# A change to a kernel

A Trainium2 kernel in raw Bass. Each change is traced through the code before it is run; then its result is given, and at the end why.

## The inputs

The reference program's inputs, by name, type and shape:

~~~text
dense_ctx: float32 [1024, 16]
ids: int32 [1024, 32]
tbl_0: float32 [1250, 64]
tbl_1: float32 [12500, 64]
tbl_2: float32 [12500, 64]
tbl_3: float32 [1250, 64]
tbl_4: float32 [125000, 64]
tbl_5: float32 [1250, 64]
tbl_6: float32 [1000, 64]
tbl_7: float32 [12500, 64]
tbl_8: float32 [12500, 64]
tbl_9: float32 [1250, 64]
tbl_10: float32 [12500, 64]
tbl_11: float32 [1250, 64]
tbl_12: float32 [125000, 64]
tbl_13: float32 [125000, 64]
tbl_14: float32 [1000, 64]
tbl_15: float32 [1000, 64]
tbl_16: float32 [12500, 64]
tbl_17: float32 [1000, 64]
tbl_18: float32 [12500, 64]
tbl_19: float32 [1000, 64]
tbl_20: float32 [12500, 64]
tbl_21: float32 [1000, 64]
tbl_22: float32 [1250, 64]
tbl_23: float32 [1000, 64]
tbl_24: float32 [1250, 64]
tbl_25: float32 [1250, 64]
tbl_26: float32 [1000, 64]
tbl_27: float32 [1000, 64]
tbl_28: float32 [1250, 64]
tbl_29: float32 [1000, 64]
tbl_30: float32 [1000, 64]
tbl_31: float32 [1000, 64]
W_top1: float32 [512, 512]
b_top1: float32 [512]
W_top2: float32 [512, 256]
b_top2: float32 [256]
W_top3: float32 [256, 1]
L0_rec_kernel: float32 [64, 496, 64]
~~~

## The kernel

This version passes the check below.

~~~python
import numpy as np
import concourse.bass as bass
from concourse import mybir
from contextlib import ExitStack
BATCH, FIELDS, EMBED, DENSE = 1024, 32, 64, 16
PAIRS = FIELDS * (FIELDS - 1) // 2
HID1, HID2 = 512, 256
P = 128
BB = 256
BLOCKS = BATCH // BB
SUB = BB // P
TILES = FIELDS // 2
UNITS = [(c, t) for c in range(1, FIELDS) for t in range((c + 1) // 2)]
QUAD = 4
QUADS = len(UNITS) // QUAD
ZGROUPS = 4
SLOTS = QUADS // ZGROUPS
assert len(UNITS) == 256 and SLOTS * 2 == 32
KCHUNK = 8
KCHUNKS = len(UNITS) // KCHUNK
KCOLS = KCHUNK * P
KAHEAD = 5
NAT, HL, MOV, PROD, KST = 4, 4, 4, 4, 4
LEAD = 7
ZLAG = 2
def z_row(n, h):
    q, tile = divmod(n, QUAD)
    group, slot = divmod(q, SLOTS)
    return group, 32 * tile + 2 * slot + h
def last_quad(t):
    return ((t + 1) ** 2 - 1) // QUAD
def first_quad(t):
    return t * t // QUAD if t else -1
SPLIT_AT = [first_quad(t) - LEAD for t in range(TILES)]
REST_AT = [q + 1 for q in SPLIT_AT]
SPREAD_AT = [max(SPLIT_AT[t] + 2, last_quad((t - MOV) % TILES) - (QUADS if t < MOV else 0) + 1) for t in range(TILES)]
assert all(SPREAD_AT[t] <= first_quad(t) for t in range(1, TILES)) and SPREAD_AT == sorted(SPREAD_AT)
assert all(SPREAD_AT[(t - HL) % TILES] - (QUADS if t < HL else 0) < SPLIT_AT[t] for t in range(TILES))
def events(at):
    out = {}
    for t, q in enumerate(at):
        out.setdefault(q % QUADS, []).append((q < 0, t))
    return out
SPLIT, REST, SPREAD = events(SPLIT_AT), events(REST_AT), events(SPREAD_AT)
AHEAD = range(min(SPLIT_AT), 0)
SPARE_ROWS = [z_row(n, 1) for n, (c, t) in enumerate(UNITS) if c == 2 * t + 1]
assert len(SPARE_ROWS) == DENSE
W1_SPLIT = {28: 0, 31: 1, 34: 2, 37: 3}
W2_SPLIT = {40: 0}
Z_SPLIT = {45: 0, 48: 1, 51: 2, 54: 3}
Z_LAST_SPLIT = {58: 0, 60: 1}
def runs(q):
    out = []
    for k in range(QUAD):
        c, t = UNITS[QUAD * q + k]
        if out and UNITS[QUAD * q + k - 1][0] == c:
            out[-1][1] += 1
        else:
            out.append([k, 1, t])
    return out
def tower(nc, ids, tables, kern, dense, w1, b1, w2, b2, w3, out):
    f32, f32r, u32 = mybir.dt.float32, mybir.dt.float32r, mybir.dt.uint32
    ALU, ACT = mybir.AluOpType, mybir.ActivationFunctionType
    with ExitStack() as ctx:
        def sb(name, shape, dt=f32):
            return ctx.enter_context(nc.sbuf_tensor(name, shape, dt))
        def pb(name, shape):
            return ctx.enter_context(nc.psum_tensor(name, shape, f32))
        def sem(name):
            return ctx.enter_context(nc.semaphore(name))
        z_dram = nc.dram_tensor("z_dram", (ZGROUPS, P, BATCH), f32, kind="Internal").ap()
        with nc.sbuf_tensor("k_split", [P, len(UNITS) * P], f32r) as k_split:
            pass
        over, over_bytes = ExitStack(), [0]
        with over:
            def sb2(name, shape, dt=f32):
                over_bytes[0] += 4 * int(np.prod(shape[1:]))
                return (over.enter_context(nc.sbuf_tensor(name, shape, dt)),
                        min(QUADS, -(-over_bytes[0] // (4 * P * QUAD))))
            w1_sb, _ = sb2("w1_sb", [P, ZGROUPS, HID1])
            w2_sb, _ = sb2("w2_sb", [P, HID1 // P, HID2])
            zT, mlp_raw_quads = sb2("zT", [P, ZGROUPS, BATCH])
            w1_hl, _ = sb2("w1_hl", [P, 2, ZGROUPS, HID1], f32r)
            w2_hl, w_quads = sb2("w2_hl", [P, 2, HID1 // P, HID2], f32r)
            z_hl, z_quads = sb2("z_hl", [P, 2, ZGROUPS, BATCH], f32r)
            h1_hl, _ = sb2("h1_hl", [P, 2, HID1 // P, BATCH], f32r)
            h2T, _ = sb2("h2T", [P, HID2 // P, BATCH])
            y_sb, _ = sb2("y_sb", [1, BATCH])
        assert over_bytes[0] <= 4 * P * len(UNITS)
        ctx.enter_context(nc.sbuf_tensor("k_split_space", [P, len(UNITS) * P], f32r))
        rows = sb("rows", [P, 2, TILES, BB])
        nat = sb("nat", [P, NAT, SUB, P])
        hl = sb("hl", [P, HL, 2, BB], f32r)
        mov = sb("mov", [P, MOV, 2, 2, BB], f32r)
        prod = sb("prod", [P, PROD, QUAD, BB])
        z_sb = sb("z_sb", [P, 2, BB])
        ids_sb = sb("ids_sb", [P, BATCH // P * FIELDS], u32)
        ident = sb("ident", [P, P])
        sel = sb("sel", [P, 62])
        w3_sb = sb("w3_sb", [P, HID2 // P])
        b1_sb = sb("b1_sb", [P, HID1 // P])
        b2_sb = sb("b2_sb", [P, HID2 // P])
        def k_raw(s):
            return rows[:, 1, 4 * s:4 * s + 4, :].rearrange("p a b -> p (a b)")
        def h1_raw(n):
            return w1_sb[:, n % 4, :]
        u_ps = [pb(f"u_ps{s}", [P, QUAD, BB]) for s in range(2)]
        t_ps = pb("t_ps", [P, BB])
        z_ps = [pb(f"z_ps{h}", [P, 2, BB]) for h in range(2)]
        ids_in, ident_zero, ident_ready = sem("ids_in"), sem("ident_zero"), sem("ident_ready")
        sel_zero, sel_ready = sem("sel_zero"), sem("sel_ready")
        gathered = [sem(f"gathered{s}") for s in range(NAT)]
        transposed, rows_ready, lo_ready, mov_ready = sem("transposed"), sem("rows_ready"), sem("lo_ready"), sem("mov_ready")
        k_in = [sem(f"k_in{s}") for s in range(KST)]
        k_hi_ready, k_ready = sem("k_hi_ready"), sem("k_ready")
        u_ready, prod_ready, summed = sem("u_ready"), sem("prod_ready"), sem("summed")
        z_out = sem("z_out")
        z_saved = sem("z_saved")
        small_in, w_in, z_back = sem("small_in"), sem("w_in"), sem("z_back")
        z_last_out = sem("z_last_out")
        dense_in = [sem(f"dense_in{n}") for n in range(3)]
        w_hi_ready, w_ready, zs_hi_ready, z_ready = sem("w_hi_ready"), sem("w_ready"), sem("zs_hi_ready"), sem("z_ready")
        h1_ps_ready, h1_relu, h1_hi_ready, h1_ready = sem("h1_ps_ready"), sem("h1_relu"), sem("h1_hi_ready"), sem("h1_ready")
        h2_ps_ready, h2_ready = sem("h2_ps_ready"), sem("h2_ready")
        y_ps_ready, y_ready, stored = sem("y_ps_ready"), sem("y_ready"), sem("stored")
        def over_blocks(eng, body):
            body(0, True, False)
            with eng.Fori(1, BLOCKS - 1) as b:
                body(b, False, False)
            body(BLOCKS - 1, False, True)
        def h_ps(n):
            return u_ps[(n // 2) % 2][:, 2 * (n % 2):2 * (n % 2) + 2, :].rearrange("p a b -> p (a b)")
        block = ctx.enter_context(nc.Block())
        @block.gpsimd
        def _(pool):
            pool.wait_ge(ids_in, 16)
            for T in range(BLOCKS * TILES):
                b, t = divmod(T, TILES)
                if T >= NAT:
                    pool.wait_ge(transposed, T - NAT + 1)
                for f in (2 * t, 2 * t + 1):
                    for s in range(SUB):
                        col = (SUB * b + s) * FIELDS + f
                        pool.indirect_dma_start(
                            nat[:, T % NAT, s, (f % 2) * EMBED:(f % 2 + 1) * EMBED], None, tables[f],
                            bass.IndirectOffsetOnAxis(ids_sb[:, col:col + 1], 0)).then_inc(gathered[T % NAT], 16)
                if T == 0:
                    nc.gpsimd.memset(ident[:], 0.0).then_inc(ident_zero, 1)
                    pool.wait_ge(ident_zero, 1)
                    nc.gpsimd.affine_select(out=ident[:], in_=ident[:], compare_op=ALU.not_equal, fill=1.0, base=0,
                                            pattern=[[-1, P]], channel_multiplier=1).then_inc(ident_ready, 1)
        @block.sync
        def _(sp):
            sp.dma_start(ids_sb[:], ids).then_inc(ids_in, 16)
            for ch in range(KCHUNKS):
                if ch >= KST:
                    sp.wait_ge(k_ready, ch - KST + 1)
                for half in range(2):
                    sp.dma_start(k_raw(ch % KST)[EMBED * half:EMBED * (half + 1), :], kern[ch]).then_inc(k_in[ch % KST], 16)
            sp.dma_start(w3_sb[:], w3).then_inc(small_in, 16)
            sp.dma_start(b1_sb[:], b1).then_inc(small_in, 16)
            sp.dma_start(b2_sb[:], b2).then_inc(small_in, 16)
            done = (BLOCKS - 1) * BB
            sp.wait_ge(u_ready, (BLOCKS - 1) * QUADS + mlp_raw_quads)
            sp.dma_start(w1_sb[:], w1).then_inc(w_in, 16)
            sp.dma_start(w2_sb[:], w2).then_inc(w_in, 16)
            sp.wait_ge(z_saved, 32 * (BLOCKS - 1))
            sp.dma_start(zT[:, :, 0:done], z_dram[:, :, 0:done].rearrange("g p n -> p g n")).then_inc(z_back, 16)
            def dense_rows(groups, cols, landed):
                for k, (g, r) in enumerate(SPARE_ROWS):
                    if g in groups:
                        sp.dma_start(zT[r:r + 1, g, cols], dense[k:k + 1, cols]).then_inc(landed, 16)
            sp.wait_ge(z_back, 16)
            dense_rows((0, 1, 2, 3), slice(0, done), dense_in[0])
            for h in range(2):
                sp.wait_ge(z_last_out, h + 1)
                dense_rows((2 * h, 2 * h + 1), slice(done, BATCH), dense_in[1 + h])
            sp.wait_ge(y_ready, 2)
            sp.dma_start(out, y_sb[:]).then_inc(stored, 16)
            sp.wait_ge(stored, 16)
        @block.scalar
        def _(act):
            def k_round(ch):
                act.wait_ge(k_in[ch % KST], 32 * (ch // KST + 1))
                nc.scalar.activation(k_split[:, ch * KCOLS:(ch + 1) * KCOLS], k_raw(ch % KST), ACT.Copy).then_inc(k_hi_ready, 1)
            def split_tile(b, t):
                first, second = isinstance(b, int) and b == 0, isinstance(b, int) and b == 1
                act.wait_ge(transposed, b * TILES + t + 1)
                nc.scalar.activation(hl[:, t % HL, 0, :], t_ps[:], ACT.Copy)
                if t == 0 and second:
                    act.wait_ge(k_ready, KCHUNKS)
                elif t == 0 and not first:
                    act.wait_ge(prod_ready, (b - 1) * QUADS)
                nc.scalar.activation(rows[:, b % 2, t, :], t_ps[:], ACT.Copy).then_inc(rows_ready, 1)
            def spread_tile(b, t):
                act.wait_ge(lo_ready, b * TILES + t + 1)
                if t >= MOV:
                    act.wait_ge(u_ready, b * QUADS + last_quad(t - MOV) + 1)
                elif not (isinstance(b, int) and b == 0):
                    act.wait_ge(u_ready, (b - 1) * QUADS + last_quad(t - MOV + TILES) + 1)
                for f in range(2):
                    for half in range(2):
                        op = nc.scalar.activation(mov[EMBED * half:EMBED * (half + 1), t % MOV, f],
                                                  hl[EMBED * f:EMBED * (f + 1), t % HL], ACT.Copy)
                op.then_inc(mov_ready, 1)
            def z_evacuate(b, h):
                act.wait_ge(summed, b * QUADS + (h + 1) * (QUADS // 2))
                if not (isinstance(b, int) and b == 0 and h == 0):
                    act.wait_ge(z_saved, 32 * b + 16 * h)
                nc.scalar.activation(z_sb[:], z_ps[h][:], ACT.Copy).then_inc(z_out, 1)
                act.wait_ge(z_out, 2 * b + h + 1)
                act.dma_start(z_dram[2 * h:2 * h + 2, :, bass.ds(b * BB, BB)].rearrange("g p n -> p g n"),
                              z_sb[:]).then_inc(z_saved, 16)
            def z_evacuate_last(h):
                act.wait_ge(summed, (BLOCKS - 1) * QUADS + (h + 1) * (QUADS // 2))
                nc.scalar.activation(zT[:, 2 * h:2 * h + 2, (BLOCKS - 1) * BB:], z_ps[h][:], ACT.Copy).then_inc(z_last_out, 1)
            def mlp_round(q):
                if q in W1_SPLIT:
                    g = W1_SPLIT[q]
                    if g == 0:
                        act.wait_ge(w_in, 32)
                        act.wait_ge(u_ready, (BLOCKS - 1) * QUADS + w_quads)
                    nc.scalar.activation(w1_hl[:, 0, g, :], w1_sb[:, g, :], ACT.Copy).then_inc(w_hi_ready, 1)
                if q in W2_SPLIT:
                    nc.scalar.activation(w2_hl[:, 0], w2_sb[:], ACT.Copy).then_inc(w_hi_ready, 1)
                if q in Z_SPLIT:
                    g = Z_SPLIT[q]
                    if g == 0:
                        act.wait_ge(dense_in[0], 16 * DENSE)
                        act.wait_ge(u_ready, (BLOCKS - 1) * QUADS + z_quads)
                    done = (BLOCKS - 1) * BB
                    nc.scalar.activation(z_hl[:, 0, g, 0:done], zT[:, g, 0:done], ACT.Copy).then_inc(zs_hi_ready, 1)
                if q in Z_LAST_SPLIT:
                    z_last_round(Z_LAST_SPLIT[q])
            def z_last_round(g):
                h = g // 2
                act.wait_ge(dense_in[1 + h], 16 * sum(sg // 2 == h for sg, _ in SPARE_ROWS))
                done = (BLOCKS - 1) * BB
                nc.scalar.activation(z_hl[:, 0, g, done:], zT[:, g, done:], ACT.Copy).then_inc(zs_hi_ready, 1)
            for ch in range(KAHEAD):
                k_round(ch)
            for q in AHEAD:
                for _, t in SPLIT.get(q % QUADS, []):
                    split_tile(0, t)
                for _, t in SPREAD.get(q % QUADS, []):
                    spread_tile(0, t)
            def body(b, first, last):
                ch = KAHEAD
                for q in range(QUADS):
                    if q == ZLAG + 1 and not first:
                        z_evacuate(b - 1, 1)
                    if q == QUADS // 2 + ZLAG + 1:
                        if last:
                            z_evacuate_last(0)
                        else:
                            z_evacuate(b, 0)
                    for nxt, t in SPLIT.get(q, []):
                        if not (nxt and last):
                            split_tile(b + 1 if nxt else b, t)
                    for nxt, t in SPREAD.get(q, []):
                        if not (nxt and last):
                            spread_tile(b + 1 if nxt else b, t)
                    if first and q % 2 == 0 and ch < KCHUNKS:
                        k_round(ch)
                        ch += 1
                    if last:
                        mlp_round(q)
            over_blocks(act, body)
            z_evacuate_last(1)
            act.wait_ge(small_in, 48)
            def h1_out(n):
                m, cols = n % (HID1 // P), slice(n // (HID1 // P) * 512, (n // (HID1 // P) + 1) * 512)
                act.wait_ge(h1_ps_ready, n + 1)
                if n >= 4:
                    act.wait_ge(h1_ready, n - 3)
                nc.scalar.activation(h1_raw(n), h_ps(n), ACT.Relu, bias=b1_sb[:, m:m + 1]).then_inc(h1_relu, 1)
                act.wait_ge(h1_relu, n + 1)
                nc.scalar.activation(h1_hl[:, 0, m, cols], h1_raw(n), ACT.Copy).then_inc(h1_hi_ready, 1)
            h1_out(0)
            for g in (2, 3):
                z_last_round(g)
            for n in range(1, 8):
                h1_out(n)
            n = 8
            for hb in range(2):
                cols = slice(hb * 512, (hb + 1) * 512)
                for m in range(HID2 // P):
                    act.wait_ge(h2_ps_ready, n - 7)
                    nc.scalar.activation(h2T[:, m, cols], h_ps(n), ACT.Relu, bias=b2_sb[:, m:m + 1]).then_inc(h2_ready, 1)
                    n += 1
            for hb in range(2):
                act.wait_ge(y_ps_ready, hb + 1)
                nc.scalar.activation(y_sb[0:1, hb * 512:(hb + 1) * 512], h_ps(n)[0:1, :], ACT.Copy).then_inc(y_ready, 1)
                n += 1
        @block.vector
        def _(dve):
            nc.vector.memset(sel[:], 0.0).then_inc(sel_zero, 1)
            dve.wait_ge(sel_zero, 1)
            nc.vector.memset(sel[0:EMBED, 30:31], 1.0).then_inc(sel_ready, 1)
            nc.vector.memset(sel[EMBED:P, 31:32], 1.0).then_inc(sel_ready, 1)
            def k_rest(ch):
                dve.wait_ge(k_hi_ready, ch + 1)
                upper = k_split[EMBED:P, ch * KCOLS:(ch + 1) * KCOLS]
                nc.vector.tensor_tensor(upper, k_raw(ch % KST)[EMBED:P, :], upper, ALU.subtract).then_inc(k_ready, 1)
            def tile_rest(b, t):
                dve.wait_ge(rows_ready, b * TILES + t + 1)
                nc.vector.tensor_tensor(hl[:, t % HL, 1, :], rows[:, b % 2, t, :], hl[:, t % HL, 0, :],
                                        ALU.subtract).then_inc(lo_ready, 1)
            def mlp_rest(q):
                if q in W1_SPLIT:
                    g = W1_SPLIT[q]
                    dve.wait_ge(w_hi_ready, g + 1)
                    nc.vector.tensor_tensor(w1_hl[:, 1, g, :], w1_sb[:, g, :], w1_hl[:, 0, g, :], ALU.subtract).then_inc(w_ready, 1)
                if q in W2_SPLIT:
                    dve.wait_ge(w_hi_ready, ZGROUPS + 1)
                    nc.vector.tensor_tensor(w2_hl[:, 1], w2_sb[:], w2_hl[:, 0], ALU.subtract).then_inc(w_ready, 1)
                if q in Z_SPLIT:
                    g, done = Z_SPLIT[q], (BLOCKS - 1) * BB
                    dve.wait_ge(zs_hi_ready, g + 1)
                    nc.vector.tensor_tensor(z_hl[:, 1, g, 0:done], zT[:, g, 0:done], z_hl[:, 0, g, 0:done],
                                            ALU.subtract).then_inc(z_ready, 1)
                if q in Z_LAST_SPLIT:
                    z_last_rest(Z_LAST_SPLIT[q])
            def z_last_rest(g):
                done = (BLOCKS - 1) * BB
                dve.wait_ge(zs_hi_ready, ZGROUPS + g + 1)
                nc.vector.tensor_tensor(z_hl[:, 1, g, done:], zT[:, g, done:], z_hl[:, 0, g, done:],
                                        ALU.subtract).then_inc(z_ready, 1)
            for ch in range(KAHEAD):
                k_rest(ch)
            for q in AHEAD:
                for _, t in REST.get(q % QUADS, []):
                    tile_rest(0, t)
            def body(b, first, last):
                ch = KAHEAD
                for q in range(QUADS):
                    for nxt, t in REST.get(q, []):
                        if not (nxt and last):
                            tile_rest(b + 1 if nxt else b, t)
                    if first and q % 2 == 0 and ch < KCHUNKS:
                        k_rest(ch)
                        ch += 1
                    if last:
                        mlp_rest(q)
                    dve.wait_ge(u_ready, b * QUADS + q + 1)
                    if not first or q >= PROD:
                        dve.wait_ge(summed, b * QUADS + q - PROD + 1)
                    for k, count, t in runs(q):
                        op = nc.vector.tensor_tensor(prod[:, q % PROD, k:k + count, :], u_ps[q % 2][:, k:k + count, :],
                                                     rows[:, b % 2, t:t + count, :], ALU.mult)
                    op.then_inc(prod_ready, 1)
            over_blocks(dve, body)
            def h1_rest(n):
                m, cols = n % (HID1 // P), slice(n // (HID1 // P) * 512, (n // (HID1 // P) + 1) * 512)
                dve.wait_ge(h1_hi_ready, n + 1)
                nc.vector.tensor_tensor(h1_hl[:, 1, m, cols], h1_raw(n), h1_hl[:, 0, m, cols], ALU.subtract).then_inc(h1_ready, 1)
            h1_rest(0)
            for g in (2, 3):
                z_last_rest(g)
            for n in range(1, 8):
                h1_rest(n)
        @block.tensor
        def _(pe):
            def transpose(b, t):
                pe.wait_ge(gathered[t % NAT], 64 * (b * (TILES // NAT) + t // NAT + 1))
                if not (isinstance(b, int) and b == 0 and t == 0):
                    pe.wait_ge(rows_ready, b * TILES + t)
                for s in range(SUB):
                    op = nc.tensor.transpose(t_ps[:, s * P:(s + 1) * P], nat[:, t % NAT, s, :], ident[:])
                op.then_inc(transposed, 1)
            def interact(b, q, first):
                if not first or q >= 2:
                    pe.wait_ge(prod_ready, b * QUADS + q - 1)
                if first and q % (KCHUNK // QUAD) == 0:
                    ch = q // (KCHUNK // QUAD)
                    pe.wait_ge(k_ready, ch + 1)
                for k in range(QUAD):
                    n = QUAD * q + k
                    c, t = UNITS[n]
                    ct = c // 2
                    if t == 0:
                        pe.wait_ge(mov_ready, b * TILES + ct + 1)
                    for part in range(2):
                        op = nc.tensor.matmul(u_ps[q % 2][:, k, :], k_split[:, n * P:(n + 1) * P],
                                              mov[:, ct % MOV, c % 2, part, :], start=part == 0, stop=part == 1)
                op.then_inc(u_ready, 1)
            def add_up(b, q):
                group, slot = divmod(q, SLOTS)
                pe.wait_ge(prod_ready, b * QUADS + q + 1)
                if q % (QUADS // 2) == 0 and not (isinstance(b, int) and b == 0):
                    pe.wait_ge(z_out, 2 * (b - 1) + q // (QUADS // 2) + 1)
                for k in range(QUAD):
                    op = nc.tensor.matmul(z_ps[group // 2][32 * k:32 * k + 32, group % 2, :],
                                          sel[:, 30 - 2 * slot:62 - 2 * slot], prod[:, q % PROD, k, :],
                                          start=slot == 0, stop=slot == SLOTS - 1)
                op.then_inc(summed, 1)
            pe.wait_ge(ident_ready, 1)
            pe.wait_ge(sel_ready, 2)
            for q in AHEAD:
                for _, t in SPLIT.get(q % QUADS, []):
                    transpose(0, t)
            def body(b, first, last):
                for q in range(QUADS):
                    for nxt, t in SPLIT.get(q, []):
                        if not (nxt and last):
                            transpose(b + 1 if nxt else b, t)
                    interact(b, q, first)
                    if q >= ZLAG:
                        add_up(b, q - ZLAG)
                    elif not first:
                        add_up(b - 1, q - ZLAG + QUADS)
            over_blocks(pe, body)
            for q in range(QUADS - ZLAG, QUADS):
                add_up(BLOCKS - 1, q)
            def split_product(acc, weights, moving, parts, m, cols):
                for g in range(parts):
                    for x, y in ((0, 0), (1, 0), (0, 1)):
                        op = nc.tensor.matmul(acc, weights[:, x, g, m * P:(m + 1) * P], moving[:, y, g, cols],
                                              start=(g, x, y) == (0, 0, 0), stop=(g, x, y) == (parts - 1, 0, 1))
                return op
            pe.wait_ge(w_ready, ZGROUPS + 1)
            n = 0
            for hb in range(2):
                pe.wait_ge(z_ready, (1 + hb) * ZGROUPS)
                if hb == 0:
                    pe.wait_ge(prod_ready, BLOCKS * QUADS)
                for m in range(HID1 // P):
                    if n >= 4:
                        pe.wait_ge(h1_relu, n - 3)
                    split_product(h_ps(n), w1_hl, z_hl, ZGROUPS, m, slice(hb * 512, (hb + 1) * 512)).then_inc(h1_ps_ready, 1)
                    n += 1
            for hb in range(2):
                pe.wait_ge(h1_ready, 4 * (hb + 1))
                for m in range(HID2 // P):
                    if n < 12:
                        pe.wait_ge(h1_relu, min(8, n - 3))
                    split_product(h_ps(n), w2_hl, h1_hl, HID1 // P, m, slice(hb * 512, (hb + 1) * 512)).then_inc(h2_ps_ready, 1)
                    n += 1
            for hb in range(2):
                cols = slice(hb * 512, (hb + 1) * 512)
                pe.wait_ge(h2_ready, 2 * (hb + 1))
                for g in range(HID2 // P):
                    op = nc.tensor.matmul(h_ps(n)[0:1, :], w3_sb[:, g:g + 1], h2T[:, g, cols],
                                          start=g == 0, stop=g == HID2 // P - 1)
                op.then_inc(y_ps_ready, 1)
                n += 1
def kernel(**inputs):
    import concourse.bacc as bacc
    from concourse.bass_utils import run_bass_kernel_spmd
    nc = bacc.Bacc("TRN2", target_bir_lowering=False, num_devices=1)
    arrays = {}
    def dram(name, a):
        a = np.ascontiguousarray(a)
        arrays[name] = a
        return nc.dram_tensor(name, a.shape, mybir.dt.from_np(a.dtype), kind="ExternalInput").ap()
    k_in = np.asarray(inputs["L0_rec_kernel"])
    w1_in = np.asarray(inputs["W_top1"])
    first = [r * (2 * FIELDS - r - 1) // 2 - r - 1 for r in range(FIELDS)]
    k_units = np.zeros((EMBED, len(UNITS), 2, EMBED), k_in.dtype)
    w1_rows = np.zeros((ZGROUPS, P, HID1), w1_in.dtype)
    spare = 0
    for n, (c, t) in enumerate(UNITS):
        for h in range(2):
            r = 2 * t + h
            if r < c:
                k_units[:, n, h] = k_in[:, first[r] + c]
                w1_rows[z_row(n, h)] = w1_in[first[r] + c]
            else:
                w1_rows[z_row(n, h)] = w1_in[PAIRS + spare]
                spare += 1
    kern = k_units.reshape(EMBED, KCHUNKS, KCOLS).transpose(1, 0, 2)
    ids = np.asarray(inputs["ids"]).reshape(BATCH // P, P, FIELDS).transpose(1, 0, 2).reshape(P, -1).view(np.uint32)
    args = [dram("ids", ids), [dram(f"tbl_{f}", np.asarray(inputs[f"tbl_{f}"])) for f in range(FIELDS)],
            dram("kern", kern), dram("dense", np.asarray(inputs["dense_ctx"]).T),
            dram("w1", w1_rows.transpose(1, 0, 2)), dram("b1", np.asarray(inputs["b_top1"]).reshape(-1, P).T),
            dram("w2", np.asarray(inputs["W_top2"]).reshape(-1, P, HID2).transpose(1, 0, 2)),
            dram("b2", np.asarray(inputs["b_top2"]).reshape(-1, P).T),
            dram("w3", np.asarray(inputs["W_top3"]).reshape(-1, P).T)]
    out = nc.dram_tensor("out", (1, BATCH), mybir.dt.float32, kind="ExternalOutput").ap()
    tower(nc, *args, out)
    r = run_bass_kernel_spmd(nc, [arrays], core_ids=[0])
    return r.results[0]["out"].reshape(BATCH, 1)
~~~

## The check

Each version is built for the chip and then run in the instruction-level simulator with its race detector on. The run must end, and the outputs must be finite and agree with the reference within bounds. A version can fail by a data race, a semaphore race, a deadlock, NaN or inf, wrong values, a read of memory that it has not written, or a refusal by the build. The simulator fills memory that was never written with NaN and refuses most reads of bytes that still belong to an earlier tile. The race detector takes semaphore waits and drains, with what follows from them, as order. Queue order serves between TensorE's matmuls and transposes, except in the row-tile case below; on another engine it does not order a compute instruction's write after an earlier compute instruction's read, whatever the distance. It also counts as data races, when nothing orders them, two engines on one PSUM bank and 32-partition quadrant, reads included; two matmuls from different row tiles of one tiling mode into one bank and quadrant; and two Pool instructions in which different Q7 cores both read or both write the same 16 partitions, the cores being counted from each operand's start partition. A wait on an engine's compute instruction covers its earlier compute instructions. Most reads of SBUF or PSUM bytes last written under another tensor's name are refused, padding included.

## Change 1, to the kernel above

~~~diff
--- before.py
+++ after.py
@@ -45,6 +45,12 @@
 AHEAD = range(min(SPLIT_AT), 0)
 SPARE_ROWS = [z_row(n, 1) for n, (c, t) in enumerate(UNITS) if c == 2 * t + 1]
 assert len(SPARE_ROWS) == DENSE
+POOL_CHUNKS = list(range(KAHEAD, KCHUNKS, 2))
+def lookup_quad(T):
+    return SPLIT_AT[(T - NAT) % TILES] + (T - NAT) // TILES * QUADS
+POOL_REST = {}
+for _ch in POOL_CHUNKS:
+    POOL_REST.setdefault(next(T for T in range(NAT, 2 * TILES) if lookup_quad(T) >= 2 * (_ch - KAHEAD)), []).append(_ch)
 W1_SPLIT = {28: 0, 31: 1, 34: 2, 37: 3}
 W2_SPLIT = {40: 0}
 Z_SPLIT = {45: 0, 48: 1, 51: 2, 54: 3}
@@ -112,7 +118,7 @@
         gathered = [sem(f"gathered{s}") for s in range(NAT)]
         transposed, rows_ready, lo_ready, mov_ready = sem("transposed"), sem("rows_ready"), sem("lo_ready"), sem("mov_ready")
         k_in = [sem(f"k_in{s}") for s in range(KST)]
-        k_hi_ready, k_ready = sem("k_hi_ready"), sem("k_ready")
+        k_hi_ready, k_ready_dve, k_ready_pool = sem("k_hi_ready"), sem("k_ready_dve"), sem("k_ready_pool")
         u_ready, prod_ready, summed = sem("u_ready"), sem("prod_ready"), sem("summed")
         z_out = sem("z_out")
         z_saved = sem("z_saved")
@@ -123,6 +129,15 @@
         h1_ps_ready, h1_relu, h1_hi_ready, h1_ready = sem("h1_ps_ready"), sem("h1_relu"), sem("h1_hi_ready"), sem("h1_ready")
         h2_ps_ready, h2_ready = sem("h2_ps_ready"), sem("h2_ready")
         y_ps_ready, y_ready, stored = sem("y_ps_ready"), sem("y_ready"), sem("stored")
+        def wait_chunk(eng, ch):
+            if ch in POOL_CHUNKS:
+                eng.wait_ge(k_ready_pool, POOL_CHUNKS.index(ch) + 1)
+            else:
+                eng.wait_ge(k_ready_dve, ch + 1 - sum(other < ch for other in POOL_CHUNKS))
+        def k_rest(eng, ch):
+            eng.wait_ge(k_hi_ready, ch + 1)
+            upper = k_split[EMBED:P, ch * KCOLS:(ch + 1) * KCOLS]
+            return eng.tensor_tensor(upper, k_raw(ch % KST)[EMBED:P, :], upper, ALU.subtract)
         def over_blocks(eng, body):
             body(0, True, False)
             with eng.Fori(1, BLOCKS - 1) as b:
@@ -136,6 +151,8 @@
             pool.wait_ge(ids_in, 16)
             for T in range(BLOCKS * TILES):
                 b, t = divmod(T, TILES)
+                for ch in POOL_REST.get(T, []):
+                    k_rest(pool, ch).then_inc(k_ready_pool, 1)
                 if T >= NAT:
                     pool.wait_ge(transposed, T - NAT + 1)
                 for f in (2 * t, 2 * t + 1):
@@ -154,7 +171,7 @@
             sp.dma_start(ids_sb[:], ids).then_inc(ids_in, 16)
             for ch in range(KCHUNKS):
                 if ch >= KST:
-                    sp.wait_ge(k_ready, ch - KST + 1)
+                    wait_chunk(sp, ch - KST)
                 for half in range(2):
                     sp.dma_start(k_raw(ch % KST)[EMBED * half:EMBED * (half + 1), :], kern[ch]).then_inc(k_in[ch % KST], 16)
             sp.dma_start(w3_sb[:], w3).then_inc(small_in, 16)
@@ -188,7 +205,8 @@
                 act.wait_ge(transposed, b * TILES + t + 1)
                 nc.scalar.activation(hl[:, t % HL, 0, :], t_ps[:], ACT.Copy)
                 if t == 0 and second:
-                    act.wait_ge(k_ready, KCHUNKS)
+                    for ch in range(KCHUNKS - 2, KCHUNKS):
+                        wait_chunk(act, ch)
                 elif t == 0 and not first:
                     act.wait_ge(prod_ready, (b - 1) * QUADS)
                 nc.scalar.activation(rows[:, b % 2, t, :], t_ps[:], ACT.Copy).then_inc(rows_ready, 1)
@@ -298,10 +316,6 @@
             dve.wait_ge(sel_zero, 1)
             nc.vector.memset(sel[0:EMBED, 30:31], 1.0).then_inc(sel_ready, 1)
             nc.vector.memset(sel[EMBED:P, 31:32], 1.0).then_inc(sel_ready, 1)
-            def k_rest(ch):
-                dve.wait_ge(k_hi_ready, ch + 1)
-                upper = k_split[EMBED:P, ch * KCOLS:(ch + 1) * KCOLS]
-                nc.vector.tensor_tensor(upper, k_raw(ch % KST)[EMBED:P, :], upper, ALU.subtract).then_inc(k_ready, 1)
             def tile_rest(b, t):
                 dve.wait_ge(rows_ready, b * TILES + t + 1)
                 nc.vector.tensor_tensor(hl[:, t % HL, 1, :], rows[:, b % 2, t, :], hl[:, t % HL, 0, :],
@@ -327,7 +341,7 @@
                 nc.vector.tensor_tensor(z_hl[:, 1, g, done:], zT[:, g, done:], z_hl[:, 0, g, done:],
                                         ALU.subtract).then_inc(z_ready, 1)
             for ch in range(KAHEAD):
-                k_rest(ch)
+                k_rest(dve, ch).then_inc(k_ready_dve, 1)
             for q in AHEAD:
                 for _, t in REST.get(q % QUADS, []):
                     tile_rest(0, t)
@@ -338,7 +352,8 @@
                         if not (nxt and last):
                             tile_rest(b + 1 if nxt else b, t)
                     if first and q % 2 == 0 and ch < KCHUNKS:
-                        k_rest(ch)
+                        if ch not in POOL_CHUNKS:
+                            k_rest(dve, ch).then_inc(k_ready_dve, 1)
                         ch += 1
                     if last:
                         mlp_rest(q)
@@ -373,7 +388,7 @@
                     pe.wait_ge(prod_ready, b * QUADS + q - 1)
                 if first and q % (KCHUNK // QUAD) == 0:
                     ch = q // (KCHUNK // QUAD)
-                    pe.wait_ge(k_ready, ch + 1)
+                    wait_chunk(pe, ch)
                 for k in range(QUAD):
                     n = QUAD * q + k
                     c, t = UNITS[n]
@@ -405,10 +420,12 @@
                         if not (nxt and last):
                             transpose(b + 1 if nxt else b, t)
                     interact(b, q, first)
-                    if q >= ZLAG:
-                        add_up(b, q - ZLAG)
-                    elif not first:
-                        add_up(b - 1, q - ZLAG + QUADS)
+                    if q % 2:
+                        for z in (q - ZLAG - 1, q - ZLAG):
+                            if z >= 0:
+                                add_up(b, z)
+                            elif not first:
+                                add_up(b - 1, z + QUADS)
             over_blocks(pe, body)
             for q in range(QUADS - ZLAG, QUADS):
                 add_up(BLOCKS - 1, q)
~~~

### Trace

**Step 1. Hunks, in order.**
- Constants: `POOL_CHUNKS`, `lookup_quad`, `POOL_REST` assign K chunks to Pool iterations T.
- `k_ready` becomes `k_ready_dve` and `k_ready_pool`.
- `wait_chunk` and a shared `k_rest(eng, ch)` are added. They touch `k_split`, and `k_raw`, which lies in `rows[:, 1]`.
- Pool: `k_rest(pool, ch)` runs before the `transposed` wait of iteration T.
- SP: the slot reuse wait is `wait_chunk(sp, ch - KST)`.
- ACT: before the first write of `rows[:, 1]`, it waits for chunks 30 and 31.
- DVE: the old `k_rest` is removed, chunks 0 to 4 stay, and Pool chunks are skipped in the body while `ch` still advances.
- PE: `interact` waits with `wait_chunk(pe, ch)`.
- PE: `add_up` runs in pairs at odd q. It touches `z_ps`, `prod` and `summed`.

**Step 2. The table.** `first_quad` for t = 0..15 is -1,0,1,2,4,6,9,12,16,20,25,30,36,42,49,56. Therefore `SPLIT_AT` is -8,-7,-6,-5,-3,-1,2,5,9,13,18,23,29,35,42,49. `POOL_CHUNKS` is 5,7,...,31, which is 14 chunks. Chunk 5 needs a lookup of at least 0, giving T=10 (quad 2). Chunks 7, 9, 11, 13 and 15 go to T=11 to 15. Chunks 17 and 19 go to T=16 (quad 29), 21 to T=17, 23 and 25 to T=18, 27 and 29 to T=19. Chunk 31 needs 52 and goes to T=20 (-8+64=56). Every `next` finds a value, and the dictionary order is the chunk order.

**Step 3. Semaphore counts.** DVE increments for 0..4, then 6,8,...,30: 18 in all. `wait_chunk` for 4 gives 5. For 6 it gives 6+1-1=6, the sixth increment. For 30 it gives 31-13=18. Pool chunk 5 waits for 1 and chunk 31 for 14. Each semaphore has one incrementing engine in program order, and each count names its chunk exactly.

**Step 4. Can Pool's new waits deadlock?** Pool chunk ch waits for `k_hi_ready` ch+1, which ACT gives at quad 2(ch-5).
- T=10: tiles 0..9 are gathered. ACT at quad 0 needs tiles up to 5.
- T=16, chunk 19: ACT must reach quad 28. Tiles 0..15 are gathered, and tile 11 (quad 23) is the newest needed.
- T=20, chunk 31: ACT must reach quad 52. Tile 15 at quad 49 is gathered, and tiles 16..19 too.

In general ACT's quad is at most the split quad of tile T-4, while T-1 is gathered already. The reverse direction: chunk 19's load waits for chunk 15, done at T=15. Before T=15, Pool has waited only for `transposed` 11, tile 10 at quad 18, while chunk 15 itself belongs to quad 20. PE needs chunk 15 only at quad 30. Minimal T makes this hold for every chunk: the last tile Pool waited for has a split quad below 2(ch-5). No cycle closes through gathers.

**Step 5. Raw slots.** DMA ch overwrites slot ch%4 after chunk ch-4 is finished. That chunk's subtraction began after `eng.wait_ge(k_hi_ready, ch + 1)`, so ACT's read of both halves is ordered too. DMA 9 waits for Pool count 1 (chunk 5) and DMA 10 for DVE count 6 (chunk 6). No other engine reads those slots.

**Step 6. Overwrite of `rows[:, 1]`.** `split_tile(1, 0)` runs in the first body at quad 56. The last users are chunks 28 and 30 on DVE, 29 and 31 on Pool. Waits of 18 and 14 cover all of them, since a wait on an engine's compute instruction covers its earlier compute instructions. ACT's own reads come through `k_hi_ready`. Chunk 31's Pool work needs only ACT's quad 52, so ACT is not blocked at 56 for ever.

**Step 7. PE reads and later overlays.** PE waits for each chunk at even q in the first body: quad 10 for chunk 5, quad 62 for chunk 31. Later blocks inherit those. The overlay loads of `w1_sb` wait on `u_ready`, which follows PE's waits on both semaphores. Did any reader lean on the old `k_ready` for something else? Take ACT's reuse of `hl`: tile 4 overwrites tile 0 in slot 0. `transpose` waits for `rows_ready` 4, after spread 0 at quad -6, and ACT waits for `transposed`. That chain contains no K semaphore.

**Step 8. Pool legality and cores.** The operands are SBUF, fp32 and fp32r, all starting at partition 64; no PSUM. Subtraction is elementwise, which the Trainium skill allows on GpSimd, only slower. It does not say how GpSimd treats an fp32r output; the same shape and types ran on DVE. Counted from the operand start, core 0 handles 64 to 79 here, while in the `ident` memset and `affine_select` core 4 does. Is there an order between them? `affine_select` gives `ident_ready`, PE waits for it before any transpose, and Pool waited for `transposed` from T=4 on, before T=10. So they are ordered. Pool subtractions share one core mapping. The gathers are DMAs into `nat`, a different tensor; whether their offset reads count as Q7 reads is not printed.

**Step 9. Paired `add_up`, first trips.** In block 0, q=1 gives z=-2,-1, skipped. q=3 gives 0,1, and q=63 gives 60,61; the tail `range(62, 64)` gives the rest. In later blocks q=1 gives 62,63 of b-1. Every quad occurs once and in order, so `start` and `stop` are preserved.

**Step 10. Does the pairing starve DVE?** At quad q DVE needs `summed` through q-4. For q=4 this is quad 0, summed at PE step 3, which needs products 0 and 1. For q=5 it is quad 1, also step 3. For q=6 it is quad 2, at step 5, which needs product 3. PE reaches `interact(5)` with product 3, and DVE owes product 5 only later. Across blocks, q=0 needs 61 counts and has 62; q=1 needs 62; q=2 needs 63, given at step 1, whose last product is 63 of b-1. No cycle.

**Step 11. Z evacuation.** ACT at q=3 waits for all 64 sums of b-1, given at PE step 1. At q=35 it waits for 32, given at step 33 (z=30,31). `add_up(b, 0)` at step 3 waits for `z_out` 2(b-1)+1; `add_up(b, 32)` at step 35 waits for 2(b-1)+2, given by ACT at q=3. While ACT reads `z_ps[1]`, PE writes `z_ps[0]`, another bank (512 fp32 each). The semaphore lines are intact.

**Step 12. Weighing.** No fault appears. The riskiest new access is Pool's in-place write of `k_split[EMBED:P, ...]` with its read of `k_raw`. It is closed by `eng.wait_ge(k_hi_ready, ch + 1)` before and `wait_chunk` in SP, ACT and PE after. What remains open is an unstated rule about fp32r output on Pool or about Q7 core accounting against gathers. The forecast is a pass.

Verdict before the run: it passes the check (chance of passing: 80 in 100).

### Result

The version failed with a data race.

~~~text
RaceCondition: Serialization hazard (Pool instruction with Q7 core 4 reading SBUF partitions 64-79 then Pool instruction with Q7 core 0 reading SBUF partitions 64-79): the earlier instruction completes at semaphore $105 >= 192 and engine Pool has only waited for $105 >= 128 when the current instruction issues; two Q7 cores both reading, or both writing, the same 16 SBUF partitions at the same time can corrupt data and hang the Pool engine (seen on trn2 hardware). Make the Pool engine wait for the earlier instruction's completion before it issues the current one.
Earlier instruction:
I-170 :  PL DMACopy out=[dt.float32@nat_set+192:[[1024, 128], [1, 64]]] in=[dt.float32@tbl_17_set:[[64, 1000], [1, 64]], dt.uint32@ids_sb_set+49:[[256, 128], [1, 1]], R[Pool_last_index_168]] queue=qPoolDynamic mode=Copy oob_is_err=True cce_op=AluOpType.bypass single_packet=False ant_dge_precooked=False  update:S[gathered0]+=16
Current instruction:
I-185 :  PL TensorTensor wait:S[k_hi_ready]>=6 out=[dt.float32r@k_split_set+2102272:[[32768, 64], [1, 1024]]] in=[dt.float32@rows_set+529408:[[8192, 64], [1, 1024]], dt.float32r@k_split_set+2102272:[[32768, 64], [1, 1024]]] op=AluOpType.subtract  update:S[k_ready_pool]++1
~~~

## Trying a fix

I-170 is the last gather of T=8: `tbl_17`, slot 0, s=1. `gathered0` grows by 64 per tile, so it completes at 192; Pool knows only T=4's 128. Its index read of `ids_sb` starts at partition 0, so core 4 reads partitions 64-79. I-185 is chunk 5 at T=10. Its operands start at 64, so core 0 reads those partitions. The new `k_rest(pool, ch)` line set this off. At T, earlier `transposed` waits cover tiles through T-5, so T-4 to T-1 are left open. The reverse pair has the same slip: gathers follow a subtraction that Pool never awaited. This repair supplies both orders at the Pool call; `k_ready_pool` serves the second. Waiting there keeps the gathers ahead elsewhere and keeps the subtractions on Pool.

~~~diff
--- before.py
+++ after.py
@@ -152,6 +152,10 @@
             for T in range(BLOCKS * TILES):
                 b, t = divmod(T, TILES)
+                if T in POOL_REST:
+                    for prev in range(T - NAT, T):
+                        pool.wait_ge(gathered[prev % NAT], 64 * (prev // NAT + 1))
                 for ch in POOL_REST.get(T, []):
                     k_rest(pool, ch).then_inc(k_ready_pool, 1)
+                    wait_chunk(pool, ch)
                 if T >= NAT:
                     pool.wait_ge(transposed, T - NAT + 1)
~~~

At T=10 the waits are 128 on slots 2 and 3 and 192 on slots 0 and 1, exactly the gathers issued so far. `wait_chunk` then finishes each subtraction before the next gather. The added waits need only work Pool has already issued, so they close no cycle; later increments of these semaphores come from Pool after the waits. `ident` work is already ordered through `transposed`. The remaining risk is a different fault hidden by this early stop, such as one in the paired sums. Chance of passing: 88 in 100.

The patched version passed the check.

The run confirms that completion waits both ways at Pool's subtractions satisfy the check; it was not run on a chip. The patch cures the fault and keeps the subtractions on Pool. It gives up their overlap with the gathers before and after. No run tested the reverse wait alone. Where one T holds two chunks, as T=16 does, the wait between them orders equal core mappings and could be left out.

## Why change 1 failed

The rule comes from the check: two Pool instructions in which different Q7 cores both read, or both write, the same 16 partitions need completion order between them. Before the change Pool's only compute was the `ident` memset and `affine_select`, which start at partition 0 like the gathers' index reads, so the core mappings agreed. A chip can be harmed: the message cites corruption and hangs on trn2, and the Trainium skill's GPSIMD page says consecutive Pool instructions are no barrier between cores.

The trace in hindsight. Step 8 went wrong. It compared core mappings for the `ident` instructions only, then set the gathers aside with "The gathers are DMAs into `nat`, a different tensor". The hazard goes by partitions, so a different tensor closes nothing. The printed call passes `ids_sb[:, col:col + 1]`, a Pool operand over all 128 partitions from partition 0, next to one cut at `EMBED:P`. The Trainium skill's DMA page puts the descriptor work of such a DMA on the Q7 cores.

The step's own mapping, applied to that operand, shows the clash. Step 4 noted that tiles 0 to 9 are gathered by T=10, but issued is not completed. Step 12 named the core accounting as open and still called the access "closed by `eng.wait_ge(k_hi_ready, ch + 1)` before". That wait orders ACT's rounding, not the gathers. The chunk table of step 2, the counts of step 3 and the `add_up` schedule of steps 9 and 10 hold.

To carry over. When compute is moved onto Pool, also among indirect DMAs, map the Q7 cores of each Pool instruction from its operands' start partitions. Wherever different cores both read, or both write, the same 16 partitions, even in different tensors, the later instruction must be ordered after the earlier one's completion, whichever of the two comes first.
